# Double-buffering the up-projection PSUM bank in the per-expert body loop, with the TensorE waits rearranged to match

A Trainium2 kernel in raw Bass, reviewed for correctness before it was run.

## The reference

~~~python
import numpy as np
import jax
import jax.numpy as jnp
def _softmax(x, axis=-1):
    return jax.nn.softmax(x, axis=axis)
def _gelu(x):
    return jax.nn.gelu(x, approximate=True)
def _silu(x):
    return jax.nn.silu(x)
def _sigmoid(x):
    return jax.nn.sigmoid(x)
def _layernorm(x, axis=-1, eps=1e-05):
    m = jnp.mean(x, axis=axis, keepdims=True)
    v = jnp.var(x, axis=axis, keepdims=True)
    return (x - m) / jnp.sqrt(v + eps)
def _scatter_add(tgt, idx, src, axis=0):
    return tgt.at[idx].add(src)
def _segment_sum(src, seg, n):
    return jax.ops.segment_sum(src, seg, n)
kernel_name = 'mk_flamingo_gated_d1_seqx_r4_f5b802'
def setup_inputs(seed: int=0):
    np.random.seed(seed)
    _w = jnp.asarray
    def _rec_inputs():
        import jax
        import jax.numpy as jnp
        _rk = jax.random.key(seed)
        x = 0.5 + 0.2887 * jax.random.normal(jax.random.fold_in(_rk, 1), (4, 512, 512), jnp.float32)
        _lenS = 512 - jax.random.randint(jax.random.fold_in(_rk, 7), (4,), 0, max(1, 512 // 4) + 1, jnp.int32)
        _lenS2 = 512 - jax.random.randint(jax.random.fold_in(_rk, 8), (4,), 0, max(1, 512 // 4) + 1, jnp.int32)
        _ctx_512P = jax.random.normal(jax.random.fold_in(_rk, 11), (4, 16, 128), jnp.float32)
        _ctx_512c = jax.random.dirichlet(jax.random.fold_in(_rk, 511), 0.3 * jnp.ones((16,), jnp.float32), (4, 512))
        _ctx_512t = jnp.einsum('bsk,bkd->bsd', _ctx_512c, _ctx_512P)
        _ctx_512t = _ctx_512t * jax.lax.rsqrt(jnp.mean(jnp.square(_ctx_512t)) + 1e-12) * 0.953939
        ctx_512 = -0.000392918 + 0.999932 * (_ctx_512t + 0.3 * jax.random.normal(jax.random.fold_in(_rk, 611), (4, 512, 128), jnp.float32))
        _g = jax.random.normal(jax.random.fold_in(_rk, 9001), (2, 1), jnp.float32)
        _g = jnp.sign(_g) * jnp.maximum(jnp.abs(_g), 1.0) + (_g == 0) * 1.0
        g_xattn = _g[0]
        g_ffn = _g[1]
        return (x, ctx_512, g_xattn, g_ffn)
    x, ctx_512, g_xattn, g_ffn = _rec_inputs()
    def _L0_xattn_setup():
        import jax, jax.numpy as jnp
        import numpy as np
        B, N, D = (16, 512, 128)
        H = 4
        TOP_K_RATIO = 0.3
        key = jax.random.key(seed)
        k1, k2, k3, k4 = jax.random.split(key, 4)
        h = jax.random.normal(k1, (B, N, D), dtype=jnp.float32)
        adj_raw = jax.random.uniform(k2, (B, N, N), dtype=jnp.float32)
        lim = 1.0 / np.sqrt(D)
        Wq = jax.random.uniform(k3, (D, D), minval=-lim, maxval=lim, dtype=jnp.float32)
        Wk = jax.random.uniform(k4, (D, D), minval=-lim, maxval=lim, dtype=jnp.float32)
        gamma_raw = jnp.float32(-0.85)
        return {'h': h, 'adj_raw': adj_raw, 'Wq': Wq, 'Wk': Wk, 'gamma_raw': gamma_raw}
    _L0_xattn_all = _L0_xattn_setup()
    _L0_xattn_in = {k: v for k, v in _L0_xattn_all.items() if k in ('Wq', 'Wk', 'gamma_raw')}
    del _L0_xattn_all
    def _L0_ffn_setup():
        import jax, jax.numpy as jnp
        import numpy as np
        NUM_ACT = 2
        key = jax.random.key(seed)
        k1, k2, k3, k4, k5 = jax.random.split(key, 5)
        B, S, D, I, E = (4, 128, 512, 1024, 8)
        x = jax.random.normal(k1, (B, S, D), dtype=jnp.float32)
        gate_w = jax.random.normal(k2, (E, D), dtype=jnp.float32) * 0.02
        w1 = jax.random.normal(k3, (E, I, D), dtype=jnp.float32) * 0.02
        w2 = jax.random.normal(k4, (E, D, I), dtype=jnp.float32) * 0.02
        w3 = jax.random.normal(k5, (E, I, D), dtype=jnp.float32) * 0.02
        return {'x': x, 'gate_w': gate_w, 'w1': w1, 'w2': w2, 'w3': w3}
    _L0_ffn_all = _L0_ffn_setup()
    _L0_ffn_in = {k: v for k, v in _L0_ffn_all.items() if k in ('gate_w', 'w1', 'w2', 'w3')}
    del _L0_ffn_all
    return {'x': x, 'ctx_512': ctx_512, 'g_xattn': g_xattn, 'g_ffn': g_ffn, 'L0_xattn_Wq': _L0_xattn_in['Wq'], 'L0_xattn_Wk': _L0_xattn_in['Wk'], 'L0_xattn_gamma_raw': _L0_xattn_in['gamma_raw'], 'L0_ffn_gate_w': _L0_ffn_in['gate_w'], 'L0_ffn_w1': _L0_ffn_in['w1'], 'L0_ffn_w2': _L0_ffn_in['w2'], 'L0_ffn_w3': _L0_ffn_in['w3']}
def reference(x, ctx_512, g_xattn, g_ffn, L0_xattn_Wq, L0_xattn_Wk, L0_xattn_gamma_raw, L0_ffn_gate_w, L0_ffn_w1, L0_ffn_w2, L0_ffn_w3):
    import jax
    import jax.numpy as jnp
    def _L0_xattn_ref(h, adj_raw, Wq, Wk, gamma_raw):
        import jax, jax.numpy as jnp
        import numpy as np
        B, N, D = (16, 512, 128)
        H = 4
        TOP_K_RATIO = 0.3
        b, n, dm = h.shape
        d = dm // H
        Q = (h @ Wq.T).reshape(b, n, H, d).transpose(0, 2, 1, 3)
        K = (h @ Wk.T).reshape(b, n, H, d).transpose(0, 2, 1, 3)
        sim = jnp.einsum('bhnd,bhmd->bnm', Q, K) / (jnp.sqrt(jnp.float32(d)) * H)
        k = max(1, int(n * TOP_K_RATIO))
        topk_vals = jax.lax.top_k(sim, k)[0]
        threshold = topk_vals[:, :, -1:]
        sparse_mask = (sim >= threshold).astype(sim.dtype)
        A_learned = jax.nn.sigmoid(sim) * sparse_mask
        A_learned = (A_learned + jnp.swapaxes(A_learned, -1, -2)) * 0.5
        gamma = jax.nn.sigmoid(gamma_raw)
        return (1.0 - gamma) * adj_raw + gamma * A_learned
    def _L0_ffn_ref(x, gate_w, w1, w2, w3):
        import jax, jax.numpy as jnp
        import numpy as np
        NUM_ACT = 2
        B, S, D = x.shape
        xt = x.reshape(-1, D)
        scores = jnp.einsum('ti,ei->te', xt, gate_w)
        probs = jax.nn.softmax(scores, axis=-1)
        expert_weights, expert_indices = jax.lax.top_k(probs, NUM_ACT)
        expert_weights = expert_weights / expert_weights.sum(axis=-1, keepdims=True)
        x1 = jax.nn.silu(jnp.einsum('ti,eoi->teo', xt, w1))
        x3 = jnp.einsum('ti,eoi->teo', xt, w3)
        expert_outs_all = jnp.einsum('teo,eio->tei', x1 * x3, w2)
        sel = jnp.take_along_axis(expert_outs_all, expert_indices[:, :, None], axis=1)
        out = jnp.einsum('tai,ta->ti', sel, expert_weights)
        return out.reshape(B, S, D)
    x = x + jnp.tanh(g_xattn[0]) * _L0_xattn_ref(ctx_512, _layernorm(x, axis=-1), L0_xattn_Wq, L0_xattn_Wk, L0_xattn_gamma_raw)
    x = x + jnp.tanh(g_ffn[0]) * _L0_ffn_ref(_layernorm(x, axis=-1), L0_ffn_gate_w, L0_ffn_w1, L0_ffn_w2, L0_ffn_w3)
    return x
_drawn_inputs = setup_inputs
def setup_inputs(seed=0):
    import zlib
    import numpy as np
    out = dict(_drawn_inputs(seed))
    spreads = {}
    factors = {}
    for name, (base, spread) in spreads.items():
        noise = np.random.default_rng([zlib.crc32(name.encode()), seed]).standard_normal(out[name].shape)
        drawn = base * np.exp(spread * noise) if base else spread * noise
        out[name] = jnp.asarray(drawn.astype(out[name].dtype))
    for name, factor in factors.items():
        out[name] = (out[name] * factor).astype(out[name].dtype)
    return out
~~~

## The kernel before

This version passed the check below.

Parts that the change does not touch are left out, as marked.

~~~python
from contextlib import ExitStack
import concourse.bass as bass
from concourse import mybir
F32 = mybir.dt.float32
F32R = mybir.dt.float32r
BF16 = mybir.dt.bfloat16
F16 = mybir.dt.float16
I8 = mybir.dt.int8
I32 = mybir.dt.int32
U32 = mybir.dt.uint32
ALU = mybir.AluOpType
ACT = mybir.ActivationFunctionType
AX = mybir.AxisListType
P = 128
B, N, D = 4, 512, 512
TOKENS = B * N
TB = N // P
TILES = B * TB
HALF = TILES // 2
KTH = int(N * 0.3)
SIM_SCALE = 1.0 / (32.0 ** 0.5 * 4.0)
EPS = 1e-5
E, I = 8, 1024
DC = D // P
IC = I // P
COLS = 512
PAIR = 2 * TB
PICKS = 2 * PAIR
EARLY, WRITTEN = 1, 2
PER = TOKENS // P + 2 * EARLY
PLACES = E * PER
REGION = PER * P
META, TOKEN, SCALE, SHIFT = D, D + E, D + E + 1, D + E + 2
ROW = D + E + 3
GROUPS, OPS, OPW = 3, 4, 1024
SEARCH = 4
ON_VECTOR = 3
WINDOW = 8
AIM = KTH - (WINDOW + 1) / 2
NEWTON = 180.5
BIG = 3.0e38
WORK_END = 2064
SCRATCH = TB * N + 2 * N
WARM = 10
EVERY = 2
SIGNED = range(EVERY - 1, TILES, EVERY)
FLAGGED = [t for t in range(TILES) if t not in SIGNED]
RING = 6
AHEAD = 5
HUGE = float(2 ** 100)
PAIR_COLS = 2 * P
WIDE_COLS = PAIR_COLS + P // 2
PAIR_TILES = ((0, P), (P, P))
WIDE_TILES = PAIR_TILES + ((PAIR_COLS, P // 2),)
MOST = 2 * TOKENS // P
BODY_ROWS = 3 * (PER // 2)
NEVER = float(MOST)
FIRST, END, PAIR_TURN, WIDE_AT, THIRD_AT, WIDE_TURN, FRESH_AT, WIDE_SO_FAR, WIDE_IN_ALL = range(9)
ENTRIES, ENTRY_ROW = 9, 12
def build(nc, x, xT, ctxT, wq_rows, wk_rows, gateT, weights, gains, out):
    found = nc.dram_tensor("found", (P + TOKENS + 2 * P, ROW), F32).ap()
# ... lines 62 to 69 left out
    with stack:
        def sb(name, shape, dt=F32, on=stack):
            return on.enter_context(nc.sbuf_tensor(name, shape, dt))
        def sem(name):
            return stack.enter_context(nc.semaphore(name))
# ... lines 75 to 94 left out
        S = front[:, 0:TILES * N].rearrange("p (t n) -> p t n", n=N)
# ... lines 96 to 182 left out
        xT_lo = sb("xT_lo", [P, DC, P], F32R)
        act_g = sb("act_g", [P, 2, COLS])
        h = sb("h", [P, 2, COLS])
        hT_hi = sb("hT_hi", [P, 2, COLS], F32R)
# ... lines 187 to 193 left out
        y_body = sb("y_body", [P, 2, D])
        xT_body_hi = sb("xT_body_hi", [P, DC, WIDE_COLS], F32R)
        xT_body_lo = sb("xT_body_lo", [P, DC, WIDE_COLS], F32R)
        ctx_sb = work[:, 0:2048].rearrange("p (b n) -> p b n", b=B)
        base_score = wk[:, :].rearrange("p (t e) -> p t e", e=E)
        wqk = scratch[:, 0:P]
        ones = scratch[:, P:2 * P]
        sim_stats = scratch[:, 2 * P:2 * P + 6 * TILES].rearrange("p (b i s) -> p b i s", b=B, s=6)
        pads = scratch[:, 512:512 + 3 * ROW].rearrange("p (j n) -> p j n", j=3)
        pad = pads[:, 0, :]
        xT_in_raw = [raw[:, 1 + k // 2, DC * N * (k % 2):DC * N * (k % 2 + 1)].rearrange("p (c n) -> p c n", c=DC) for k in range(B)]
        QT = [work[:, 2048 + N * k:2048 + N * (k + 1)] for k in range(B)]
        flags = [work[:, 4096 + 256 * k:4352 + 256 * k].bitcast(BF16) for k in range(ON_VECTOR)]
        signs = [work[:, 4864 + 128 * k:4992 + 128 * k].bitcast(I8) for k in range(2 * (HALF - ON_VECTOR))]
        over = [work[:, 4096 + 256 * k:4352 + 256 * k].bitcast(BF16) for k in range(HALF)]
        over += [raw[:, 2, 256 * k:256 * (k + 1)].bitcast(BF16) for k in range(HALF)]
        squares_x = raw[:, 2, TILES * P:TILES * P + TB * N].rearrange("p (i n) -> p i n", n=N)
        left_over = work[:, 4096:4096 + N]
        A_at = [scratch[:, 0:2048], work[:, 2048:4096], work[:, 0:2048], work[:, 2048:4096]]
        A = [at.rearrange("p (i n) -> p i n", i=TB) for at in A_at]
        routing = [scratch, xb[:, 2:4, :, :].rearrange("p b i n -> p (b i n)")]
        SLOTS = PICKS * P // 2
        in_slot = [r[:, 0:SLOTS].bitcast(F16).rearrange("p (m s) -> p m s", s=P) for r in routing]
        in_column = [r[:, SLOTS:SLOTS + PICKS * PLACES // 2].bitcast(F16).rearrange("p (m c) -> p m c", m=PICKS) for r in routing]
        early_hot = [in_slot[k][:, 0:PAIR, :] for k in (0, 0, 1)]
        squares = [scratch[:, 0:TB * N].rearrange("p (i n) -> p i n", n=N), A[2]]
        turned = [scratch[0:E, TB * N + N * k:TB * N + N * (k + 1)] for k in range(2)] + [S[0:E, 3 * TB + k, :] for k in range(2)]
        table_f = scratch[:, SCRATCH - ENTRIES * E:SCRATCH]
        over_half_f, odd_f, wide, over_half, odd = (scratch[:, SCRATCH - (ENTRIES + k) * E:SCRATCH - (ENTRIES + k - 1) * E] for k in range(1, 6))
        over_half, odd = over_half.bitcast(I32), odd.bitcast(I32)
        body_rows = scratch[:, TB * N:TB * N + E * BODY_ROWS]
        row_shift = scratch[:, TB * N + E * BODY_ROWS:TB * N + E * BODY_ROWS + 3 * PLACES].rearrange("p (j c) -> p j c", j=3)
        by_chunk = [[w[:, :, :].rearrange("p k (c w m) -> p k c w m", c=DC, w=2) for w in ws] for ws in (w_hi[0:2], w_lo[0:2])]
        by_rows = [w[:, :, :].rearrange("p k (c n) -> p k c n", c=DC) for w in (*w_hi[0:2], *w_lo[0:2])]
        raw_by_rows = [raw[:, q, :].rearrange("p (k c n) -> p k c n", k=OPS, c=DC) for q in range(2)]
        h_chunk_hi = hT_hi[:, :, :].rearrange("p s n -> p (s n)")
        h_chunk_lo = hT_lo[:, :, :].rearrange("p s n -> p (s n)")
        y_tiles = [y[:, :], y_body[:, 0, :], y_body[:, 1, :]]
        token_i = meta[:, :, :, TOKEN - D].bitcast(I32)
        even = [S[:, TB * k:TB * (k + 1), :] for k in (0, 1, 2, 1)]
        bank = [stack.enter_context(nc.psum_tensor(f"bank{k}", [P, COLS], F32)) for k in range(8)]
        GATE, UP, Y_BANK, X_BANK = (0, 2), (1, 3), 7, 6
        H_BANK = (4, 5)
        X_FIRST = 0
        UP_BODY, Y_BODY, X_BODY, X_ENTRY, X_LAST = 1, (4, 5, 3), (6, 7), (6, 3), 0
        base_ps = bank[7][:, 256:256 + TILES * (E + 1)].rearrange("p (t e) -> p t e", e=E + 1)
        gate_ps = bank[6][:, 64:64 + E]
        settled_ps = bank[6][0:1, 64:65]
        scores_ps = [bank[k][:, 128:128 + PAIR * E].rearrange("p (i e) -> p i e", e=E) for k in (7, 5)]
        rank_ps = [bank[k][:, 0:PAIR * E].rearrange("p (i e) -> p i e", e=E) for k in (7, 5)]
        early_ps = bank[7][:, PAIR * E:PAIR * E + 1]
        total_ps = bank[5][:, PAIR * E:PAIR * E + E]
        early_row_ps = bank[7][:, 96:98]
        turned_ps = [bank[k][0:E, :] for k in (4, 6, 4, 6)]
        rows_ps = bank[6][:, 0:PLACES]
        wqk_in, gate_in, gain_in_s = sem("wqk_in"), sem("gate_in"), sem("gain_in_s")
        ctx_in = [sem(f"ctx_in{b}") for b in range(B)]
        x_in = [sem(f"x_in{b}") for b in range(B)]
        xT_in = [sem(f"xT_in{b}") for b in range(B)]
        raw_in = [sem(f"raw_in{q}") for q in range(GROUPS)]
        raw_in_0 = [sem(f"raw_in_0_{q}") for q in range(GROUPS)]
        hi_in = [sem(f"hi_in{q}") for q in range(2)]
        consts = sem("consts")
        wqk_mm, wqk_set = sem("wqk_mm"), sem("wqk_set")
        qk_mm, qk_out, sim_mm, sim_out = sem("qk_mm"), sem("qk_out"), sem("sim_mm"), sem("sim_out")
        sim_moments, sd_set = sem("sim_moments"), sem("sd_set")
        probe_set = [sem("probe_set0"), sem("probe_set1")]
        act_counted = [sem("act_counted0"), sem("act_counted1")]
        probe_final, masked_set = sem("probe_final"), sem("masked_set")
        flag_set, sign_set = sem("flag_set"), sem("sign_set")
        top8_set = sem("top8_set")
        settled_set, settled_mm, thr_set = sem("settled_set"), sem("settled_mm"), sem("thr_set")
        gains_act, gains_set = sem("gains_act"), sem("gains_set")
        mean_x_set, spread_x_set, base_set = sem("mean_x_set"), sem("spread_x_set"), sem("base_set")
        ln1_set, ln2_set, third_added, blank_in = sem("ln1_set"), sem("ln2_set"), sem("third_added"), sem("blank_in")
        sig_set, A_set, AA_mm, x1_set = sem("sig_set"), sem("A_set"), sem("AA_mm"), sem("x1_set")
        x1_stored = [sem(f"x1_stored{b}") for b in range(B)]
        x1_found, meta_found = [sem(f"x1_found{b}") for b in range(B)], [sem(f"meta_found{q}") for q in range(2)]
        scores_mm, meta_set = sem("scores_mm"), sem("meta_set")
        turned_mm, turned_out = sem("turned_mm"), sem("turned_out")
        gate_sums, gate_set, base_mm, base_out, even_out = sem("gate_sums"), sem("gate_set"), sem("base_mm"), sem("base_out"), sem("even_out")
        ones_set, mean_set, spread_set = sem("ones_set"), sem("mean_set"), sem("spread_set")
        lead_set, share_set, mask_set, rank_mm = sem("lead_set"), sem("share_set"), sem("mask_set"), sem("rank_mm")
# ... lines 277 to 291 left out
        gate_chunk_mm, up_chunk_mm, y_chunk_mm = sem("gate_chunk_mm"), sem("up_chunk_mm"), sem("y_chunk_mm")
        silu_chunk, h_chunk, h_chunk_high, h_chunk_set = sem("silu_chunk"), sem("h_chunk"), sem("h_chunk_high"), sem("h_chunk_set")
        def entries(eng, e, needed=(FIRST,)):
            _, values = nc.values_load_multi_w_load_instructions(table[0:1, bass.ds(e * ENTRY_ROW, ENTRIES)], engines=[eng.engine], min_val=0, max_val=MOST,
                                                                   skip_runtime_bounds_check_because="tabulate() counts bodies, of which there are fewer than MOST")
            bounded = {FIRST: MOST - 1, WIDE_SO_FAR: E}
            return [nc.s_assert_within(v, 0, bounded[k]) if k in needed else v for k, v in enumerate(values)]
        block = stack.enter_context(nc.Block())
        @block.sync
# ... lines 301 to 345 left out
        def _(pool):
# ... lines 347 to 486 left out
            with pool.Fori(0, E) as e:
                of = entries(pool, e)
                wide_at = of[WIDE_AT]
                with pool.Fori(of[FIRST], of[END]) as n:
                    nth = pool.snap(n + 1)
                    gather_body(nth)
                    with pool.If(n == 0):
                        pool.nop()
                    with pool.Else():
                        add_body(n + WRITTEN)
                        with pool.If(n == of[THIRD_AT]):
                            add_tile(2, P // 2, third_added)
                        with pool.Else():
                            pool.nop()
                    pool.nop()
            end = pool.value_load(table[0:1, (E - 1) * ENTRY_ROW + END:(E - 1) * ENTRY_ROW + END + 1], min_val=1, max_val=MOST)
            wide_in_all = pool.value_load(table[0:1, E * ENTRY_ROW - ENTRY_ROW + WIDE_IN_ALL:E * ENTRY_ROW - ENTRY_ROW + WIDE_IN_ALL + 1], min_val=0, max_val=E)
            add_body(end + WRITTEN)
            with pool.If(entries(pool, E - 1, ())[WIDE_AT] < MOST):
                add_tile(2, P // 2, third_added)
            with pool.Else():
                pool.nop()
            pool.wait_ge(y_added, end * 32 + 48)
# ... lines 510 to 512 left out
        def _(pe):
# ... lines 514 to 553 left out
            def close_tile(t):
                if t in FLAGGED:
                    pe.wait_ge(flag_set, FLAGGED.index(t) + 1)
                    last = nc.tensor.matmul(bank[t % RING][:, :], minus_huge[:, :], over[t], start=False, stop=True)
                else:
                    pe.wait_ge(sign_set, SIGNED.index(t) + 1)
                    nc.tensor.matmul(bank[t % RING][:, :], huge[:, :], over[t], start=True, stop=False)
# ... lines 561 to 598 left out
            def ranks(q):
# ... lines 600 to 605 left out
                if q == 0:
                    last = nc.tensor.matmul(early_ps, ones_b[:, :], before[:, 1, 0:1], start=True, stop=True)
                else:
                    last = nc.tensor.matmul(total_ps, ones_b[:, :], before[:, 2, :], start=True, stop=True)
                last.then_inc(rank_mm, 1)
# ... lines 611 to 624 left out
            def three(out_ap, hi, lo, hi_w, lo_w, start, stop):
                nc.tensor.matmul(out_ap, hi, hi_w, start=start, stop=False)
                nc.tensor.matmul(out_ap, lo, hi_w, start=False, stop=False)
                return nc.tensor.matmul(out_ap, hi, lo_w, start=False, stop=stop)
            def transpose_x(n, into=X_BANK):
                pe.wait_ge(xn_set, n)
                for c in range(DC):
                    last = nc.tensor.transpose(bank[into][:, c * P:(c + 1) * P], xtile[:, c * P:(c + 1) * P], ident[:, :])
                last.then_inc(xT_mm, 1)
            def first_layer(s, which, c):
                into = (GATE if which == 0 else UP)[s]
                last = three(bank[into][:, :].rearrange("p (k m) -> p k m", k=OPS), xT_hi[:, c, :], xT_lo[:, c, :],
                             by_chunk[0][s][:, :, c, which, :], by_chunk[1][s][:, :, c, which, :], c == 0, c == DC - 1)
                if c == DC - 1 and which == 0:
                    last.then_inc(gate_mm[s], 1)
                return last
            def turn_pair(into):
                for c in range(DC):
                    for j in range(2):
                        at = c % 2 * PAIR_COLS + j * P
                        last = nc.tensor.transpose(bank[into[c // 2]][:, at:at + P], x_body[:, j, c * P:(c + 1) * P], ident[:, :])
                last.then_inc(x_body_mm, 1)
            def turn_last():
                half = P // 2
                for c in range(DC):
                    last = nc.tensor.transpose(bank[X_LAST][:, c * half:(c + 1) * half], x_body[0:half, 2, c * P:(c + 1) * P], ident[0:half, 0:half])
                last.then_inc(x_last_mm, 1)
            def transpose_h(s):
# ... lines 653 to 655 left out
            def second_layer(chunks):
                for k in chunks:
                    s, cols = k // DC, slice(k % DC * P, (k % DC + 1) * P)
                    w_cols = slice(k % 2 * COLS, (k % 2 + 1) * COLS)
                    last = three(bank[Y_BANK][:, :], hT_hi[:, s, cols], hT_lo[:, s, cols], w_hi[2][:, k // 2, w_cols],
                                 w_lo[2][:, k // 2, w_cols], k == 0, k == IC - 1)
                return last
            add_transposed(0, range(TB))
# ... lines 664 to 681 left out
            for g in range(WRITTEN):
# ... lines 683 to 694 left out
                    first_layer(1, 0, c)
                    first_layer(1, 1, c).then_inc(piece_done[1], 1)
                if g == 1:
                    all_blocks(0)
                    all_blocks(1)
                for c in range(2, DC):
                    if g == 0:
                        pe.wait_ge(lo_set[1], c + 1)
                    first_layer(1, 0, c)
                if g == 0:
                    early_blocks(2)
                pe.wait_ge(h_set[0], nth)
                transpose_h(0)
                for c in range(2, DC):
                    first_layer(1, 1, c).then_inc(piece_done[1], 1)
                pe.wait_ge(hT_set[0], nth)
                if g == 0:
                    pe.wait_ge(lo_set[2], 1)
                pe.wait_ge(y_out, nth)
                second_layer([0])
                pe.wait_ge(h_set[1], nth)
                if g == 0:
                    pe.wait_ge(place_set, 2)
                transpose_h(1)
                second_layer([1]).then_inc(piece_done[2], 1)
                pe.wait_ge(hT_set[1], nth)
                for k in range(1, OPS):
                    if k == OPS - 1 and g + 1 < WRITTEN:
                        transpose_x(nth + 1)
                    elif k == OPS - 1:
                        pe.wait_ge(x_body_set, 1)
                        turn_pair(X_ENTRY)
                        turn_last()
                    if g == 0:
                        pe.wait_ge(lo_set[2], k + 1)
                    second_layer([2 * k, 2 * k + 1]).then_inc(piece_done[2], 1)
            def up_or_gate(k, which, cols):
                s, j = k // OPS, k % OPS
                into = bank[UP_BODY] if which else bank[GATE[k % 2]]
                for c in range(DC):
                    last = three(into[:, 0:cols], by_chunk[0][s][:, j, c, which, :], by_chunk[1][s][:, j, c, which, :],
                                 xT_body_hi[:, c, 0:cols], xT_body_lo[:, c, 0:cols], c == 0, c == DC - 1)
                return last
            def y_of(k, tiles):
                at = k % 3 * WIDE_COLS
                w_cols = slice(k % 2 * COLS, (k % 2 + 1) * COLS)
                for j, (first, rows) in enumerate(tiles):
                    cols = slice(at + first, at + first + rows)
                    last = three(bank[Y_BODY[j]][0:rows, :], h_chunk_hi[:, cols], h_chunk_lo[:, cols], w_hi[2][:, k // 2, w_cols],
                                 w_lo[2][:, k // 2, w_cols], k == 0, k == IC - 1)
                last.then_inc(y_chunk_mm, 1)
            pe.wait_ge(table_set, 1)
            with pe.Fori(0, E) as e:
                split = [pe.snap(e * OPS + j + 1) for j in range(OPS)]
                of = entries(pe, e)
                wide_at = of[WIDE_AT]
                with pe.Fori(of[FIRST], of[END]) as n:
                    nth = pe.snap(n + 1)
                    next_nth = pe.snap(n + 2)
                    y_free = pe.snap(n + WRITTEN + 1)
                    chunk = [pe.snap(n * IC + k + 1) for k in range(IC)]
                    def y_chunk(k, tiles):
                        pe.wait_ge(h_chunk_set, chunk[k])
                        pe.wait_ge(lo_set[2], split[k // 2])
                        if k == 0:
                            pe.wait_ge(y_out, y_free)
                        y_of(k, tiles)
                    def body(cols, tiles):
                        pe.wait_ge(xT_body_set, nth)
                        for k in range(IC):
                            pe.wait_ge(lo_set[k // OPS], split[k % OPS])
                            up_or_gate(k, 0, cols).then_inc(gate_chunk_mm, 1)
                            if k > 0:
                                pe.wait_ge(h_chunk, chunk[k - 1])
                            up_or_gate(k, 1, cols).then_inc(up_chunk_mm, 1)
                            if k == 6:
                                pe.wait_ge(x_body_set, next_nth)
                                turn_pair(X_BODY)
                            if k == IC - 1:
                                turn_last()
                            if k >= 2:
                                y_chunk(k - 2, tiles)
                        y_chunk(IC - 2, tiles)
                        y_chunk(IC - 1, tiles)
                    with pe.If(n != wide_at):
                        body(PAIR_COLS, PAIR_TILES)
                    with pe.Else():
                        body(WIDE_COLS, WIDE_TILES)
                    pe.nop()
        @block.scalar
        def _(act):
            act.dma_start(gain_in[:, :], gains.partition_broadcast(P)).then_inc(gain_in_s, 16)
            nc.scalar.preload_act_table(ACT.Sigmoid)
            act.wait_ge(gain_in_s, 16)
            nc.scalar.activation(tanh_x, gain_in[:, 0:1], ACT.Tanh)
            nc.scalar.activation(gamma, gain_in[:, 1:2], ACT.Sigmoid)
            nc.scalar.activation(tanh_f, gain_in[:, 2:3], ACT.Tanh).then_inc(gains_act, 1)
            act.wait_ge(wqk_mm, 1)
            nc.scalar.activation(wqk[:, :], bank[7][:, 0:P], ACT.Copy).then_inc(wqk_set, 1)
            def projected(b):
                act.wait_ge(qk_mm, b + 1)
                nc.scalar.activation(QT[b], bank[4 + b % 2][:, :], ACT.Copy).then_inc(qk_out, 1)
            def similar(b):
                for i in range(TB):
                    act.wait_ge(sim_mm, b * TB + i + 1)
                    nc.scalar.activation(S[:, b * TB + i, :], bank[i][:, :], ACT.Copy).then_inc(sim_out, 1)
            def count(half, k):
                act.wait_ge(probe_set[half], k + 1)
                for n in range(ON_VECTOR, HALF):
                    t = half * HALF + n
                    last = nc.scalar.activation(signs[half * (HALF - ON_VECTOR) + n - ON_VECTOR], S[:, t, :], ACT.Sign,
                                                bias=probe[k % 2][:, t, 0:1], scale=-1.0, accum_out=act_sum[:, t:t + 1])
                last.then_inc(act_counted[half], 1)
            projected(0)
            projected(1)
            similar(0)
            projected(2)
            similar(1)
            projected(3)
            similar(2)
            similar(3)
            count(0, 0)
            for k in range(SEARCH):
                count(1, k)
                if k + 1 < SEARCH:
                    count(0, k + 1)
# ... lines 821 to 826 left out
            def sigmoids(b):
                if b == 0:
# ... lines 829 to 831 left out
                    act.wait_ge(blank_in, 16)
                else:
                    act.wait_ge(masked_set, TILES)
                if b == 3:
# ... lines 836 to 910 left out
            def silu(s, nth):
                act.wait_ge(gate_mm[s], nth)
                nc.scalar.activation(act_g[:, s, :], bank[GATE[s]][:, :], ACT.Silu).then_inc(silu_set[s], 1)
            def h_high(s, nth):
                act.wait_ge(hT_mm[s], nth)
# ... lines 916 to 934 left out
            def last_high(nth):
                act.wait_ge(x_last_mm, nth)
                nc.scalar.activation(xT_body_hi[:, :, PAIR_COLS:WIDE_COLS], bank[X_LAST][:, 0:DC * P // 2].rearrange("p (c n) -> p c n", c=DC),
                                     ACT.Copy).then_inc(x_body_hi, 1)
            normal_body(0)
            act.wait_ge(x_body_mm, 1)
            pair_high(0, X_ENTRY)
            pair_high(1, X_ENTRY)
            last_high(1)
            act.wait_ge(table_set, 1)
            with act.Fori(0, E) as e:
                of = entries(act, e)
                arrived = act.snap(e * 16 + 16)
                with act.Fori(of[FIRST], of[END]) as n:
                    nth = act.snap(n + 1)
                    next_nth = act.snap(n + 2)
                    chunk = [act.snap(n * IC + k + 1) for k in range(IC)]
                    def silu_of(k, cols):
                        act.wait_ge(gate_chunk_mm, chunk[k])
                        nc.scalar.activation(act_g[:, k % 2, 0:cols], bank[GATE[k % 2]][:, 0:cols], ACT.Silu).then_inc(silu_chunk, 1)
                    def chunk_high(k, cols):
                        act.wait_ge(h_chunk, chunk[k])
                        nc.scalar.activation(h_chunk_hi[:, k % 3 * WIDE_COLS:k % 3 * WIDE_COLS + cols], h[:, k % 2, 0:cols],
                                             ACT.Copy).then_inc(h_chunk_high, 1)
                    def fresh_high(k):
                        q, j = k // OPS, k % OPS
                        if j == 0:
                            act.wait_ge(raw_in[q], arrived)
                        act.wait_ge(up_chunk_mm, chunk[k])
                        split_high(q, [j])
                    def fresh_high_2(j):
                        if j == 0:
                            act.wait_ge(raw_in[2], arrived)
                        act.wait_ge(y_chunk_mm, chunk[2 * j + 1])
                        split_high(2, [j])
                    def body(cols, turn):
                        for k in range(IC - 1):
                            silu_of(k, cols)
                            chunk_high(k, cols)
                            if turn:
                                fresh_high(k)
                            if k == 2:
                                with act.If(n == of[FRESH_AT]):
                                    split_high(1, [OPS - 1])
                                    split_high(2, [2, 3])
                                with act.Else():
                                    act.nop()
                            if turn and k in (4, 6):
                                fresh_high_2(k // 2 - 2)
                            if k == 4:
                                normal_body(nth)
                        silu_of(IC - 1, cols)
                        act.wait_ge(x_body_mm, next_nth)
                        act.wait_ge(up_chunk_mm, chunk[IC - 1])
                        pair_high(0, X_BODY)
                        chunk_high(IC - 1, cols)
                        pair_high(1, X_BODY)
                        last_high(next_nth)
                    with act.If(n == of[PAIR_TURN]):
                        body(PAIR_COLS, True)
                    with act.Else():
                        with act.If(n == of[WIDE_TURN]):
                            body(WIDE_COLS, True)
                        with act.Else():
                            with act.If(n == of[WIDE_AT]):
                                body(WIDE_COLS, False)
                            with act.Else():
                                body(PAIR_COLS, False)
                            act.nop()
                        act.nop()
                    act.nop()
        @block.vector
        def _(dve):
            V = nc.vector
# ... lines 1009 to 1134 left out
            rows_settled = dve.value_load(settled_i[0:1, 0:1], min_val=0, max_val=TOKENS)
            with dve.If(rows_settled < TOKENS):
                with dve.Fori(0, TILES) as t:
                    V.tensor_copy(left_over, S[:, bass.ds(t, 1), :].squeeze(1))
# ... lines 1139 to 1148 left out
                    dve.drain()
            with dve.Else():
                dve.nop()
            V.memset(small[:, 3:4], 0.0).then_inc(thr_set, 1)
# ... lines 1153 to 1253 left out
            def early_slots(step):
# ... lines 1255 to 1261 left out
                for i in range(PAIR):
                    last = V.tensor_scalar(early_hot[step][:, i, :], from_one[:, 0:P] if step == 0 else from_one[:, P:2 * P],
                                           early_slot[:, i:i + 1], None, ALU.is_equal)
                last.then_inc(early_hot_set, 1)
# ... lines 1266 to 1333 left out
            def order_rows():
# ... lines 1335 to 1339 left out
                for j in range(3):
                    most = PER // 2 if j < 2 else PER // 2 - 1
                    tiles = slice(j, j + 2 * most - 1, 2)
                    V.scalar_tensor_tensor(body_rows[:, :].rearrange("p (e n j) -> p e n j", e=E, j=3)[:, :, 0:most, j],
# ... lines 1344 to 1346 left out
            def place_rows(experts):
                for e in experts:
                    skip = 3 * (WRITTEN // 2) if e == 0 else 0
                    at = 0 if e == 0 else dve.value_load(table[0:1, e * ENTRY_ROW + FIRST:e * ENTRY_ROW + FIRST + 1], min_val=1, max_val=MOST)
                    V.tensor_copy(rows_at[:, bass.ds(at * 3, BODY_ROWS - skip)], body_rows[:, e * BODY_ROWS + skip:(e + 1) * BODY_ROWS])
                    dve.drain()
# ... lines 1353 to 1364 left out
            def last_low(done):
                dve.wait_ge(x_body_hi, done)
                V.tensor_tensor(xT_body_lo[:, :, PAIR_COLS:WIDE_COLS], bank[X_LAST][:, 0:DC * P // 2].rearrange("p (c n) -> p c n", c=DC),
                                xT_body_hi[:, :, PAIR_COLS:WIDE_COLS].bitcast(F32), ALU.subtract).then_inc(xT_body_set, 1)
            def scale_tile(j):
                rows = WIDE_TILES[j][1]
                V.tensor_scalar(y_tiles[j][0:rows, :], bank[Y_BODY[j]][0:rows, :], weight_body[1][0:rows, j:j + 1], None, ALU.mult)
            def scale_body(done, added):
                dve.wait_ge(y_chunk_mm, done)
# ... lines 1374 to 1400 left out
            def product(s, nth, ups):
                dve.wait_ge(silu_set[s], nth)
                dve.wait_ge(piece_done[s], ups)
                V.tensor_tensor(h[:, s, :], bank[UP[s]][:, :], act_g[:, s, :], ALU.mult).then_inc(h_set[s], 1)
            def h_low(s, nth):
                dve.wait_ge(hhi_set[s], nth)
# ... lines 1407 to 1451 left out
            slots_and_columns(1)
            split_low(2, 0, [1])
            h_low(1, 1)
            split_low(2, 0, range(2, OPS))
            x_low(2)
            slots(0)
            scale_y(0, 0, OPS)
            take_meta()
            slots(1)
            product(0, 2, 2 * OPS)
            order_rows()
            place_rows([0])
            next_rows(0)
            h_low(0, 2)
            product(1, 2, 2 * OPS)
            h_low(1, 2)
            tabulate()
            place_rows([1])
            pair_low(0, 1, X_ENTRY)
            pair_low(1, 2, X_ENTRY)
            last_low(3)
            scale_y(0, 1, 2 * OPS)
            place_rows(range(2, E))
            with dve.Fori(0, E) as e:
                of = entries(dve, e, (FIRST, WIDE_SO_FAR))
                thirds_before = dve.snap(of[WIDE_SO_FAR] * 16)
                thirds = dve.snap(of[WIDE_SO_FAR] * 16 + 16)
                after = dve.snap(e + 1)
                before_e = dve.snap(e - 1)
                with dve.Fori(of[FIRST], of[END]) as n:
                    chunk = [dve.snap(n * IC + k + 1) for k in range(IC)]
                    x_highs = [dve.snap(n * 3 + k + 4) for k in range(3)]
                    done_before = dve.snap(n * IC)
                    added_before = dve.snap(n * 32 + 16)
                    nth = dve.snap(n + 1)
                    def chunk_product(k, cols):
                        dve.wait_ge(silu_chunk, chunk[k])
                        dve.wait_ge(up_chunk_mm, chunk[k])
                        V.tensor_tensor(h[:, k % 2, 0:cols], bank[UP_BODY][:, 0:cols], act_g[:, k % 2, 0:cols], ALU.mult).then_inc(h_chunk, 1)
                    def chunk_low(k, cols):
                        at = slice(k % 3 * WIDE_COLS, k % 3 * WIDE_COLS + cols)
                        dve.wait_ge(h_chunk_high, chunk[k])
                        V.tensor_tensor(h_chunk_lo[:, at], h[:, k % 2, 0:cols], h_chunk_hi[:, at].bitcast(F32),
                                        ALU.subtract).then_inc(h_chunk_set, 1)
                    def body(cols, turn):
                        take_body(e)
                        next_rows(nth)
                        for k in range(IC - 1):
                            chunk_product(k, cols)
                            if k == 0:
                                with dve.If(n == 0):
                                    dve.nop()
                                with dve.Else():
                                    scale_body(done_before, added_before)
                                    with dve.If(n == of[THIRD_AT]):
                                        scale_third(thirds_before)
                                    with dve.Else():
                                        no_third(thirds)
                                    pass_tokens()
                                keep_body()
                            chunk_low(k, cols)
                            if turn:
                                split_low(k // OPS, e, [k % OPS])
                            if k == 2:
                                with dve.If(n == of[FRESH_AT]):
                                    split_low(1, before_e, [OPS - 1])
                                    split_low(2, e, [2, 3])
                                with dve.Else():
                                    dve.nop()
                            if turn and k in (4, 6):
                                split_low(2, after, [k // 2 - 2])
                        chunk_product(IC - 1, cols)
                        pair_low(0, x_highs[0], X_BODY)
                        chunk_low(IC - 1, cols)
                        pair_low(1, x_highs[1], X_BODY)
                        last_low(x_highs[2])
                    with dve.If(n == of[PAIR_TURN]):
                        body(PAIR_COLS, True)
                    with dve.Else():
                        with dve.If(n == of[WIDE_TURN]):
                            body(WIDE_COLS, True)
                        with dve.Else():
                            with dve.If(n == of[WIDE_AT]):
                                body(WIDE_COLS, False)
                            with dve.Else():
                                body(PAIR_COLS, False)
                            dve.nop()
                        dve.nop()
                    dve.nop()
            end = dve.value_load(table[0:1, (E - 1) * ENTRY_ROW + END:(E - 1) * ENTRY_ROW + END + 1], min_val=1, max_val=MOST)
            of = entries(dve, E - 1, (WIDE_SO_FAR,))
            scale_body(end * IC, end * 32 + 16)
            with dve.If(of[WIDE_AT] < MOST):
                scale_third(of[WIDE_SO_FAR] * 16 + 16)
            with dve.Else():
                no_third(of[WIDE_SO_FAR] * 16 + 16)
            pass_tokens()
def kernel(x, ctx_512, g_xattn, g_ffn, L0_xattn_Wq, L0_xattn_Wk, L0_xattn_gamma_raw, L0_ffn_gate_w,
# ... lines 1550 to 1556 left out
    first = np.stack([w1, w3], axis=0).reshape(2, E, 2, OPS, P, DC, P).transpose(1, 6, 2, 3, 5, 0, 4)
    second = w2.reshape(E, D, IC, P).transpose(0, 3, 2, 1)
    arrays = {
        "x": plain(x).reshape(TOKENS, D),
# ... lines 1561 to 1569 left out
    aps = [nc.dram_tensor(k, a.shape, mybir.dt.from_np(a.dtype), kind="ExternalInput").ap() for k, a in arrays.items()]
    out = nc.dram_tensor("out", (TOKENS + 3 * P, D), F32, kind="ExternalOutput").ap()
# ... lines 1572 to 1575 left out
~~~

## The change

In the per-expert body loop every up-projection chunk accumulated into bank 1, so TensorE had to wait for VectorE to consume chunk k-1 before starting the up matmuls of chunk k. The change alternates the up chunks between bank 1 and bank 6, which is otherwise idle until the next body's tokens are transposed into it. The last two chunks stay on bank 1 so that bank 6 is free for that transpose. TensorE now waits for the product two chunks back and can run further ahead. Its branch is also reordered to test for the wide body first.

~~~diff
--- before.py
+++ after.py
@@ -234,9 +234,9 @@
         bank = [stack.enter_context(nc.psum_tensor(f"bank{k}", [P, COLS], F32)) for k in range(8)]
         GATE, UP, Y_BANK, X_BANK = (0, 2), (1, 3), 7, 6
         H_BANK = (4, 5)
         X_FIRST = 0
-        UP_BODY, Y_BODY, X_BODY, X_ENTRY, X_LAST = 1, (4, 5, 3), (6, 7), (6, 3), 0
+        UP_BODY, Y_BODY, X_BODY, X_ENTRY, X_LAST = (1, 6, 1, 6, 1, 6, 1, 1), (4, 5, 3), (6, 7), (6, 3), 0
         base_ps = bank[7][:, 256:256 + TILES * (E + 1)].rearrange("p (t e) -> p t e", e=E + 1)
         gate_ps = bank[6][:, 64:64 + E]
         settled_ps = bank[6][0:1, 64:65]
         scores_ps = [bank[k][:, 128:128 + PAIR * E].rearrange("p (i e) -> p i e", e=E) for k in (7, 5)]
@@ -729,9 +729,9 @@
                         pe.wait_ge(lo_set[2], k + 1)
                     second_layer([2 * k, 2 * k + 1]).then_inc(piece_done[2], 1)
             def up_or_gate(k, which, cols):
                 s, j = k // OPS, k % OPS
-                into = bank[UP_BODY] if which else bank[GATE[k % 2]]
+                into = bank[UP_BODY[k]] if which else bank[GATE[k % 2]]
                 for c in range(DC):
                     last = three(into[:, 0:cols], by_chunk[0][s][:, j, c, which, :], by_chunk[1][s][:, j, c, which, :],
                                  xT_body_hi[:, c, 0:cols], xT_body_lo[:, c, 0:cols], c == 0, c == DC - 1)
                 return last
@@ -762,25 +762,28 @@
                     def body(cols, tiles):
                         pe.wait_ge(xT_body_set, nth)
                         for k in range(IC):
                             pe.wait_ge(lo_set[k // OPS], split[k % OPS])
+                            if k >= 2:
+                                pe.wait_ge(h_chunk, chunk[k - 2])
                             up_or_gate(k, 0, cols).then_inc(gate_chunk_mm, 1)
-                            if k > 0:
+                            if k == IC - 1:
                                 pe.wait_ge(h_chunk, chunk[k - 1])
                             up_or_gate(k, 1, cols).then_inc(up_chunk_mm, 1)
                             if k == 6:
                                 pe.wait_ge(x_body_set, next_nth)
+                                pe.wait_ge(h_chunk, chunk[k - 1])
                                 turn_pair(X_BODY)
                             if k == IC - 1:
                                 turn_last()
                             if k >= 2:
                                 y_chunk(k - 2, tiles)
                         y_chunk(IC - 2, tiles)
                         y_chunk(IC - 1, tiles)
-                    with pe.If(n != wide_at):
+                    with pe.If(n == wide_at):
+                        body(WIDE_COLS, WIDE_TILES)
+                    with pe.Else():
                         body(PAIR_COLS, PAIR_TILES)
-                    with pe.Else():
-                        body(WIDE_COLS, WIDE_TILES)
                     pe.nop()
         @block.scalar
         def _(act):
             act.dma_start(gain_in[:, :], gains.partition_broadcast(P)).then_inc(gain_in_s, 16)
@@ -1486,9 +1489,9 @@
                     nth = dve.snap(n + 1)
                     def chunk_product(k, cols):
                         dve.wait_ge(silu_chunk, chunk[k])
                         dve.wait_ge(up_chunk_mm, chunk[k])
-                        V.tensor_tensor(h[:, k % 2, 0:cols], bank[UP_BODY][:, 0:cols], act_g[:, k % 2, 0:cols], ALU.mult).then_inc(h_chunk, 1)
+                        V.tensor_tensor(h[:, k % 2, 0:cols], bank[UP_BODY[k]][:, 0:cols], act_g[:, k % 2, 0:cols], ALU.mult).then_inc(h_chunk, 1)
                     def chunk_low(k, cols):
                         at = slice(k % 3 * WIDE_COLS, k % 3 * WIDE_COLS + cols)
                         dve.wait_ge(h_chunk_high, chunk[k])
                         V.tensor_tensor(h_chunk_lo[:, at], h[:, k % 2, 0:cols], h_chunk_hi[:, at].bitcast(F32),
~~~

## The check

The check is the build for the chip, then a run in the instruction-level simulator with its race detector on. The run must end, and the outputs must be finite and agree with the reference within bounds. The ways it can end:

A. it passes
B. a data race: two accesses to the same memory (SBUF, PSUM or DRAM) that nothing orders, a PSUM bank conflict among them
C. a semaphore race: a wait that different increments can meet, or an increment or clear that is not ordered with a wait and can change what the wait sees
D. deadlock or hang: instructions wait on each other for ever, whether the build finds the cycle, the simulator stops, or the run times out
E. NaN or inf turns up in an output or on the way
F. wrong values: finite, but they differ from the reference by more than the check allows
G. a read of memory that was never written or still holds another tile's data, or an access out of bounds
H. the build refuses the kernel: no space, an operand or instruction that the hardware rules do not allow, or a check of the builder such as low-precision accumulation
I. the chip stops the program with an error

## The review, before the run

**Bank 1 and bank 6 within a body.** PE writes with `up_or_gate(k, 1, cols)`. DVE reads in `chunk_product(k)` after `dve.wait_ge(up_chunk_mm, chunk[k])`, and that product increments `h_chunk`.
- The sequence is `(1, 6, 1, 6, 1, 6, 1, 1)`, so chunks 2 to 6 reuse the bank of chunk k-2. The new `pe.wait_ge(h_chunk, chunk[k - 2])` precedes them.
- Chunk 7 reuses chunk 6's bank, and `if k == IC - 1: pe.wait_ge(h_chunk, chunk[k - 1])` covers it.

**Bank 6 against the transposes, the place deserving least trust.** `X_BODY` is `(6, 7)`.
- At k = 6, `turn_pair(X_BODY)` overwrites bank 6, last used by up chunk 5. The added `pe.wait_ge(h_chunk, chunk[k - 1])` waits for `chunk_product(5)`.
- In the other direction, up chunk 1 of the next body overwrites bank 6 after `pair_high(0, X_BODY)` and `pair_low(0, ...)` read it. PE starts each body with `pe.wait_ge(xT_body_set, nth)`. That semaphore rises once per body, in `last_low`, which follows `pair_low` in DVE order and waits for ACT's third `x_body_hi` of the round.
- The old kernel already relied on this order for `xT_body_lo` and bank 1.
- For n = 0, `last_low(3)` brings the count to 1 after `pair_low(0, 1, X_ENTRY)` has read bank 6. Earlier tenants (`rows_ps`, `gate_ps`, `settled_ps`, `turned_ps`, `X_BANK`) ended before that entry transpose.

**Gate banks 0 and 2.** Gate k reuses the bank read by `silu_of(k - 2)`. `h_chunk` at chunk k-2 implies that silu, because the product waits on `silu_chunk`, and the wait now stands directly before gate k. `turn_last` writes bank 0 at k = 7, after the wait on `h_chunk` of chunk 6, so silu 6 is done.

**Order that the removed wait gave implicitly.**
- `act_g[:, k % 2]`: `silu_of(k)` waits for gate k, which now follows product k-2. For k = 0 and 1, `xT_body_set` follows the previous body's last products.
- `h[:, k % 2]`: `chunk_low(k - 2)` waits for `h_chunk_high` before DVE reaches product k. Unchanged.
- `h_chunk_hi` and `h_chunk_lo`, three slots: `y_chunk(k - 3)` is issued in iteration k-1, before gate and up k. `up_chunk_mm` at chunk k therefore still implies that slot's readers are done.
- Y banks 4, 5, 3: `y_chunk(0)` used to follow `h_chunk` of chunk 1. It still waits for `h_chunk_set` of chunk 0, whose `chunk_low(0)` follows `scale_body` and `scale_third` on DVE, and for `y_out`.
- Bank 7 in body 0: DVE's final `scale_y` precedes product 5, and `turn_pair` waits for product 5.
- The weight splits in `fresh_high` and `fresh_high_2` wait on `up_chunk_mm` and `y_chunk_mm` of the chunk they replace; those under `FRESH_AT` follow ACT's waits on the new body's `gate_chunk_mm`, which PE raises after the previous body's `y_chunk` calls. Unchanged.

**Deadlock.** Product k-2 needs gate and up k-2, which PE has already issued. The tightest loop is DVE's k = 4 `split_low(2, after, [0])`, which stands before product 5. It needs ACT's `fresh_high_2(0)`, hence `y_chunk(1)`, which PE issues in iteration 3. The k = 6 split needs `y_chunk(3)`, issued in iteration 5. The k = 6 waits need `normal_body`, issued by ACT at k = 4, and product 5. No cycle results.

**Semaphore counts.** `h_chunk` still rises eight times per body from DVE alone, and the waits use the existing `chunk[k]` values. No increment or clear is added. No extra register is needed, since `y_chunk` already keeps `chunk[k-2]` live past the new wait.

**Branch, shapes and numerics.** `pe.If(n == wide_at)` with the arms exchanged is equivalent to the old test, and the same comparison form is used on ACT and DVE. Columns reach at most 320 of 512. Every group opens with start at c == 0, so the Trainium skill's "PSUM — Partial Sum Buffer" page makes old bits in bank 6 harmless: the opening matmul clears them and overwrites. Banks 0, 2, 1, 6, 4, 5, 3 and 7 do not clash within the loop. Arithmetic order is unchanged. All visible uses of `UP_BODY` are indexed; a hidden use is the remaining build risk.

Chances: A 91%, B 4%, C 1%, D 2%, E 0.3%, F 0.7%, G 0.3%, H 0.5%, I 0.2%.

Forecast: A

## The result

The version passed the check.

## An earlier try

An earlier version of this change failed with a data race:

~~~text
PsumBankConflict: PSUM bank conflict (core 0): PE WRITE(bank7) and the earlier DVE READ(bank7) both use PSUM bank 7, partitions 0-31, and nothing orders them: the earlier instruction is DVE instruction #434 and engine PE is only synchronized with DVE instructions through #433. Two engines may not access one 2048-byte PSUM bank within the same 32-partition quadrant at the same time, reads included and whether or not their bytes overlap (here partitions 0-127 on DVE and 0-127 on PE): the bank is one single-ported RAM per partition and the hardware does not arbitrate. On trn2 the NEFF runs to completion and NRT reports TRAINIUM_NC_ERROR_TYPE_PSUM_COLLISION (NRT_EXEC_COMPLETED_WITH_ERR, code 1004), a colliding read can return corrupted data and a colliding Activation or DVE write is mostly dropped; measured for every pairing of a PE write, an Activation read or write and a DVE read or write in one block, clean across quadrants and across banks. Order the two with a semaphore wait, or put them on different banks. (neuron-cc's scheduler fences such pairs, in a pass concourse does not run; Tile serializes the accesses to each PSUM bank.)
[cut]
~~~

From that version to this one:

~~~diff
--- before.py
+++ after.py
@@ -229,19 +229,19 @@
         h_chunk_hi = hT_hi[:, :, :].rearrange("p s n -> p (s n)")
         h_chunk_lo = hT_lo[:, :, :].rearrange("p s n -> p (s n)")
         y_tiles = [y[:, :], y_body[:, 0, :], y_body[:, 1, :]]
         token_i = meta[:, :, :, TOKEN - D].bitcast(I32)
         even = [S[:, TB * k:TB * (k + 1), :] for k in (0, 1, 2, 1)]
         bank = [stack.enter_context(nc.psum_tensor(f"bank{k}", [P, COLS], F32)) for k in range(8)]
         GATE, UP, Y_BANK, X_BANK = (0, 2), (1, 3), 7, 6
         H_BANK = (4, 5)
         X_FIRST = 0
-        UP_BODY, Y_BODY, X_BODY, X_ENTRY, X_LAST = (1, 7, 1, 7, 1, 7, 1, 1), (4, 5, 3), (6, 7), (6, 3), 0
+        UP_BODY, Y_BODY, X_BODY, X_ENTRY, X_LAST = (1, 6, 1, 6, 1, 6, 1, 1), (4, 5, 3), (6, 7), (6, 3), 0
         base_ps = bank[7][:, 256:256 + TILES * (E + 1)].rearrange("p (t e) -> p t e", e=E + 1)
         gate_ps = bank[6][:, 64:64 + E]
         settled_ps = bank[6][0:1, 64:65]
         scores_ps = [bank[k][:, 128:128 + PAIR * E].rearrange("p (i e) -> p i e", e=E) for k in (7, 5)]
         rank_ps = [bank[k][:, 0:PAIR * E].rearrange("p (i e) -> p i e", e=E) for k in (7, 5)]
         early_ps = bank[7][:, PAIR * E:PAIR * E + 1]
         total_ps = bank[5][:, PAIR * E:PAIR * E + E]
         early_row_ps = bank[7][:, 96:98]
         turned_ps = [bank[k][0:E, :] for k in (4, 6, 4, 6)]
@@ -757,21 +757,23 @@
                         pe.wait_ge(h_chunk_set, chunk[k])
                         pe.wait_ge(lo_set[2], split[k // 2])
                         if k == 0:
                             pe.wait_ge(y_out, y_free)
                         y_of(k, tiles)
                     def body(cols, tiles):
                         pe.wait_ge(xT_body_set, nth)
                         for k in range(IC):
                             pe.wait_ge(lo_set[k // OPS], split[k % OPS])
+                            if k >= 2:
+                                pe.wait_ge(h_chunk, chunk[k - 2])
                             up_or_gate(k, 0, cols).then_inc(gate_chunk_mm, 1)
-                            if k >= 2:
-                                pe.wait_ge(h_chunk, chunk[k - 2] if k < IC - 1 else chunk[k - 1])
+                            if k == IC - 1:
+                                pe.wait_ge(h_chunk, chunk[k - 1])
                             up_or_gate(k, 1, cols).then_inc(up_chunk_mm, 1)
                             if k == 6:
                                 pe.wait_ge(x_body_set, next_nth)
                                 pe.wait_ge(h_chunk, chunk[k - 1])
                                 turn_pair(X_BODY)
                             if k == IC - 1:
                                 turn_last()
                             if k >= 2:
                                 y_chunk(k - 2, tiles)
~~~

## Which parts matter

Each of these was run through the same check:

- the change without its part at lines 766 to 767 (from `up_or_gate(k, 0, cols).then_inc(gate_chunk_mm, 1)`) of the kernel before: passed the check
- the change without its part at lines 772 to 772 (from `turn_pair(X_BODY)`) of the kernel before: failed with a data race ("PsumBankConflict: PSUM bank conflict (core 0): PE WRITE(bank6) and the earlier DVE READ(bank6) both use PSUM bank 6, partitions 0-31, and nothing orders them: the earlier instruction is DVE instruction #463 and engine PE is only synchronized with DVE instructions through #459. Two engines may not access one 2048-byte PSUM bank within the same 32-partition quadrant at the same time, reads included and whether or not their bytes overlap (here partitions 0-127 on DVE and 0-127 on PE): the bank is one single-ported RAM per partition and the hardware does not")

## Why

The change holds because every PSUM bank that PE now reaches sooner has a wait, or an older handshake, between its last reader and its next writer.

**Bank 6 under `turn_pair(X_BODY)`, k = 6.** `UP_BODY` is `(1, 6, 1, 6, 1, 6, 1, 1)`, so the last chunk in bank 6 is chunk 5, which DVE reads in `chunk_product(5)`. The wait before gate 6 covers only `chunk[4]`. The line that closes the gap is `pe.wait_ge(h_chunk, chunk[k - 1])` directly before `turn_pair(X_BODY)`.

The run without that line failed: PE's write to bank 6 met an earlier DVE read, #463, with PE synchronized only through #459. The printed order on DVE in a turning body is product 4, `chunk_low(4)`, two `split_low` calls, product 5. That is four steps if each `split_low` is one instruction. Its body is left out, so this match is a fit and not a count.

**Bank 6 under up chunk 1 at the start of a body.** No `h_chunk` wait stands before k = 2. The order comes from `pe.wait_ge(xT_body_set, nth)`, which `last_low` raises after `pair_low(0, ...)` in DVE order. Before body 0 the sequence is `pair_low(0, 1, X_ENTRY)`, `pair_low(1, 2, X_ENTRY)`, `last_low(3)`, and `X_ENTRY` is `(6, 3)`.

The earlier try shows how narrow this is. It used bank 7 in place of 6. Bank 7 is also `Y_BANK`, and `scale_y(0, 1, 2 * OPS)` stands right after `last_low(3)`. The report fits: PE knew DVE through #433 and collided with #434. `last_low` is one printed instruction. That #434 is the bank 7 read in `scale_y` is inferred, since its body is left out. Bank 6 works because its last reader stands before the handshake.

**Gate banks 0 and 2.** Gate k overwrites the bank that `silu_of(k - 2)` reads on ACT. The new wait on `chunk[k - 2]` stands before gate k, and product k-2 itself waits on `silu_chunk`. In the earlier try this wait stood after gate k, so by the printed code gates 2 to 6 were not ordered behind product k-2; gate 7 was, through the wait before `turn_pair`. The tool stopped at bank 7, and bank 6 with the wait in the late place was not run.

The kernel with the old waits (`chunk[k - 1]` before up k, from k = 1) on the new banks passed. The relaxed waits are therefore not what makes the two-bank scheme correct. They are what lets PE run ahead. The old wait before up k-1 already covered product k-2 when gate k was issued.

**Chunk 7.** Chunks 6 and 7 share bank 1, and `turn_last` writes bank 0, which held gate 6. `if k == IC - 1: pe.wait_ge(h_chunk, chunk[k - 1])` covers both, because product 6 implies silu 6. By the code, dropping it would leave up 7 unordered with product 6's read of bank 1. Not run.

**Counts, progress and values.** `h_chunk` still rises eight times per body, from DVE only. In a turning body product 5 needs `y_chunk(1)`, which PE issues in iteration 3, before the k = 6 wait for product 5, so no cycle shows in the new waits. The passing run ended with values in bounds.

The runs do not isolate the exchanged If arms.

## On a chip

No chip run is shown. By the Trainium skill's "PSUM — Partial Sum Buffer" page, an increment attached to the producing engine instruction fires at its completion, and these bank hand-offs use such increments, so the ordering should carry over. Whether the second bank makes the loop faster on a chip rests on nothing shown.

## The review in hindsight

The forecast was right. The step that decided it was treating bank 6 against the transposes as the place of least trust and closing it in both directions: the added wait for `chunk_product(5)` before `turn_pair`, and `xT_body_set` following `pair_low` at the start of a body. The run without the first wait failed on the first side, and the report of the earlier try on bank 7 fits a failure at the start of body 0.

The gate-bank paragraph also tied the place of the `chunk[k - 2]` wait, directly before gate k, to the ACT read in `silu_of(k - 2)`. That is the line which moved from the earlier try.

One step was left short. The three-slot argument for `h_chunk_hi` and `h_chunk_lo` speaks of `y_chunk(k - 3)` and does not work chunks 0 to 2, whose slots were last read by the previous body. It holds there too, because `y_chunk(IC - 2, tiles)` and `y_chunk(IC - 1, tiles)` close that body on PE; before body 0 the readers are those of `second_layer`, which also stand earlier on PE.

## What to carry to other kernels

When an accumulator moves to a second bank and a wait is loosened, list every other tenant of that bank and check its last read against the wait the new writer really passes. Bank 7 failed here with a DVE read one instruction past what PE had synchronized with, while bank 6 passed, in a version that also moved the wait on `chunk[k - 2]`. Then find what else the old wait ordered: a transpose into the borrowed bank needed its own wait once the general one was relaxed, and leaving it out gave a bank conflict.
